# A change to a kernel

A Trainium2 kernel in raw Bass. Each change is traced through the code before it is run; then its result is given, and at the end why.

## The inputs

From the reference program:

~~~python
kernel_name = 'mk_gnn_resnorm_d4_gnn_r32_e3b3e5'
~~~

The reference program's inputs, by name, type and shape:

~~~text
x: float32 [3125, 64]
src: int32 [103125]
dst: int32 [103125]
edge_type_8: int32 [103125]
node_vec1: float32 [3125, 1]
L0_gnn_W1_out: float32 [64, 64]
L0_gnn_W1_back: float32 [64, 64]
L0_gnn_W2_out: float32 [64, 64]
L0_gnn_W2_back: float32 [64, 64]
L1_gnn_W1: float32 [128, 128]
L1_gnn_b1: float32 [128]
L1_gnn_W2: float32 [128, 64]
L1_gnn_b2: float32 [64]
L2_gnn_l1_wq: float32 [64, 128]
L2_gnn_l1_bq: float32 [128]
L2_gnn_l1_wk: float32 [64, 128]
L2_gnn_l1_bk: float32 [128]
L2_gnn_l1_wv: float32 [64, 128]
L2_gnn_l1_bv: float32 [128]
L2_gnn_l1_ws: float32 [64, 64]
L2_gnn_l1_bs: float32 [64]
L2_gnn_l2_wq: float32 [64, 128]
L2_gnn_l2_bq: float32 [128]
L2_gnn_l2_wk: float32 [64, 128]
L2_gnn_l2_bk: float32 [128]
L2_gnn_l2_wv: float32 [64, 128]
L2_gnn_l2_bv: float32 [128]
L2_gnn_l2_ws: float32 [64, 64]
L2_gnn_l2_bs: float32 [64]
L3_gnn_weight: float32 [2, 8, 64, 64]
L3_gnn_root: float32 [2, 64, 64]
L3_gnn_bias: float32 [2, 64]
~~~

## The kernel

This version passes the check below. Parts that the changes do not touch are left out, as marked.

~~~python
import concourse.bass as bass
from concourse import mybir
from concourse.alu_op_type import AluOpType as ALU
from contextlib import ExitStack, contextmanager
import itertools
F32 = mybir.dt.float32
I32 = mybir.dt.int32
I16 = mybir.dt.int16
F16 = mybir.dt.float16
BF16 = mybir.dt.bfloat16
ACT = mybir.ActivationFunctionType
AX = mybir.AxisListType
ds = bass.ds
P = 128
N = 3125
E = 103125
D = 64
NREL = 8
W = -(-N // P)
NP = W * P
TAIL = N - (W - 1) * P
T = -(-E // P)
CH = -(-T // P)
NT = CH * P
# ... lines 25 to 30 stand in the diff
BW = 3
NB = -(-W // BW)
MAXR = -(-NP // 8)
MINR = 6
# ... lines 35 to 38 left out
class Own:
    def __init__(self, eng, sem):
        self.eng, self.sem, self.base, self.n = eng, sem, 0, 0
    def at(self, base):
        self.base, self.n = base, 0
    def did(self, ins):
        ins.then_inc(self.sem, 1)
        self.n += 1
    def wait(self):
        self.eng.wait_ge(self.sem, self.base + self.n)
    def do(self, ins):
        self.did(ins)
        self.wait()
def wait_alone(eng, sem, value, passed):
    eng.wait_ge(sem, value)
    eng.sem_inc(passed, 1)
class Kept:
    def __init__(self, nc):
        self.nc, self.sems = nc, []
    def sem(self, name):
        self.sems.append(self.nc.alloc_semaphore(name))
        return self.sems[-1]
# ... lines 61 to 65 left out
def allocate(nc, ctx):
    k = Kept(nc)
    def sb(name, shape, dt):
        return ctx.enter_context(nc.sbuf_tensor(name, shape, dt))
    k.ident = sb("ident", [P, P], F32)
    k.identb = sb("identb", [P, P], BF16)
    k.iota_p = sb("iota_p", [P, P], F32)
    k.wbase = sb("wbase", [P, W], F32)
    k.src_t = sb("src_t", [P, NT], F32)
    k.dst_t = sb("dst_t", [P, NT], F32)
    k.msg_row = sb("msg_row", [P, NT], I32)
    k.type_hot = sb("type_hot", [P, NT, NREL], BF16)
    k.x = sb("x", [P, W, D], F32)
    k.vec = sb("vec", [P, W], F32)
    k.cnt8 = sb("cnt8", [P, W, NREL], F32)
# ... lines 81 to 84 left out
    k.tri = sb("tri", [P, P], F32)
    k.t_min = sb("t_min", [P, CH], F32)
    k.t_max = sb("t_max", [P, CH], F32)
    k.cnt_windows = NP // 32
# ... lines 89 to 97 stand in the diff
    k.a = nc.dram_tensor("count_panels", [W, P, W, P], BF16).ap()
    k.q = nc.dram_tensor("edge_q", [NP, 2 * D], F32).ap()
    k.h = nc.dram_tensor("rel_h", [NREL * NP, D], F32).ap()
    return k
def allocate_convolution(nc, ctx, k):
    sb = lambda n, s, d: ctx.enter_context(nc.sbuf_tensor(n, s, d))
# ... lines 104 to 106 left out
def allocate_edges(nc, ctx, k):
    sb = lambda n, s, d: ctx.enter_context(nc.sbuf_tensor(n, s, d))
    k.p = sb("p", [P, W, 2 * D], F32)
def allocate_attention(nc, ctx, k):
    sb = lambda n, s, d: ctx.enter_context(nc.sbuf_tensor(n, s, d))
# ... lines 112 to 143 stand in the diff
        arrays = (src, dst, edge_type)
        @block.sync
        def _(sp):
            sp.wait_ge(blank, 5)
# ... lines 148 to 156 left out
            sp.dma_start(k.x[0:TAIL, W - 1, :], x[(W - 1) * P:N, :]).then_inc(loaded, 16)
            sp.dma_start(k.vec[:, 0:W - 1],
# ... lines 159 to 169 stand in the diff
            pool.memset(raw[0][:, CH - 1, :], 0).then_inc(blank, 1)
            pool.memset(raw[1][:, CH - 1, :], int(NO_NODE)).then_inc(blank, 1)
            pool.memset(raw[2][:, CH - 1, :], 0).then_inc(blank, 1)
            pool.memset(k.x[:, W - 1, :], 0.0).then_inc(blank, 1)
            pool.memset(k.vec[:, W - 1:W], 0.0).then_inc(blank, 1)
# ... lines 175 to 177 left out
            own.wait()
            for m in (k.ident, k.identb):
                pool.affine_select(out=m[:, :], in_=m[:, :], compare_op=ALU.not_equal, fill=1.0, base=0,
                                   pattern=[[-1, P]], channel_multiplier=1).then_inc(consts, 1)
            pool.affine_select(out=k.tri[:, :], in_=k.tri[:, :], compare_op=ALU.is_gt, fill=0.0, base=0,
                               pattern=[[1, P]], channel_multiplier=-1).then_inc(consts, 1)
            pool.iota(k.iota_p[:, :], pattern=[[1, P]], base=0, channel_multiplier=0,
# ... lines 185 to 196 stand in the diff
            v.wait_ge(loaded, 16 * 13)
# ... lines 198 to 205 stand in the diff
            v.wait_ge(kept, 3)
            own.do(v.scalar_tensor_tensor(rowf[:, :], typ[:, :], float(NP), k.src_t[:, :], ALU.mult, ALU.add))
# ... lines 208 to 247 stand in the diff
            for j in range(3):
                pe.wait_ge(floats, j + 1)
# ... lines 250 to 270 stand in the diff
        sem = lambda n: k.sem(f"{name}_{n}")
        lo = sb("lo", [count, 1], F32)
        hi = sb("hi", [count, 1], F32)
        hit = sb("hit", [count, NT], F32)
        place = sb("place", [count, NT], F32)
        bound = sb("bound", [count, 4], F32)
# ... lines 277 to 282 stand in the diff
            sem, ("consts", "spread", "own", "iterated", "before", "tabled", "stored"))
        block = ctx.enter_context(nc.Block())
        @block.gpsimd
        def _(pool):
            pool.iota(lo[:, :], pattern=[[0, 1]], base=0, channel_multiplier=nodes,
                      allow_small_or_imprecise_dtypes=True).then_inc(consts, 1)
            pool.iota(hi[:, :], pattern=[[0, 1]], base=nodes - 1, channel_multiplier=nodes,
                      allow_small_or_imprecise_dtypes=True).then_inc(consts, 1)
            pool.iota(place[:, :], pattern=[[1, NT]], base=0, channel_multiplier=0,
                      allow_small_or_imprecise_dtypes=True).then_inc(consts, 1)
        @block.tensor
        def _(pe):
            for j, t in enumerate((k.t_max, k.t_min)):
# ... lines 296 to 298 left out
                last.then_inc(spread, 1)
            pe.wait_ge(iterated, 1)
            pe.matmul(before_ps[:, 0:1], k.tri[0:count, 0:count], nf[:, 0:1], start=True,
                      stop=True).then_inc(before, 1)
        @block.vector
# ... lines 304 to 312 stand in the diff
            own.do(v.scalar_tensor_tensor(hit[:, :], place[:, :], -float(NT), hit[:, :], ALU.add, ALU.mult))
            own.do(v.tensor_reduce(bound[:, 0:1], hit[:, :], AX.X, ALU.min))
            own.do(v.tensor_scalar(bound[:, 0:1], bound[:, 0:1], float(NT), None, ALU.add))
# ... lines 316 to 334 left out
        def _(sp):
            sp.wait_ge(tabled, 1)
            sp.dma_start(table[:, :], row[:, :]).then_inc(stored, 16)
            sp.wait_ge(stored, 16)
            sp.dma_start(row_out[:, :, :], table.rearrange("(a w) c -> a w c", a=1)).then_inc(stored, 16)
            sp.wait_ge(stored, 32)
def load_row(eng, row, bounds):
    regs = [eng.alloc_register(f"row_{next(_serial)}") for _ in bounds]
    eng.load(regs, row)
    out = []
    for reg, (lo, hi) in zip(regs, bounds):
        kept = eng.alloc_register(f"row_{next(_serial)}")
# ... lines 347 to 354 stand in the diff
        sem = lambda n: k.sem(f"cnt_{n}")
        SETS = 4
        FIX = k.cnt_fixed
        WC = k.cnt_windows
        LO = NP // 4
# ... lines 360 to 365 left out
        here = [sb(f"here{u}", [P, P], I16) for u in range(SETS)]
        now = [sb(f"now{u}", [P, FIX, 2], F32) for u in range(SETS)]
# ... lines 368 to 372 left out
        rows = [sb(f"rows{u}", [P, LO], BF16) for u in range(SETS)]
# ... lines 374 to 376 left out
        ps = [ctx.enter_context(nc.psum_tensor(f"cnt_ps{u}", [P, 2 * CUT], F32)) for u in range(SETS)]
        iotas, own_v, ready, laid, hots, used, more_hots, more_used, copied, folded = map(
            sem, ("iotas", "own", "ready", "laid", "hots", "used", "more_hots", "more_used", "copied", "folded"))
        stored = [sem(f"stored{u}") for u in range(SETS)]
        passed = [sem(f"passed{e}") for e in range(3)]
        block = ctx.enter_context(nc.Block())
# ... lines 383 to 389 left out
        def _(pool):
            for t, step, base, part in ((iota_l, 1, 0, 0), (iota_k, 1, 0, 0), (kbase, P, 0, 0),
                                        (fold_i, -4, 4 * 96, 1)):
                pool.iota(t[:, :], pattern=[[step, t.shape[1]]], base=base, channel_multiplier=part,
                          allow_small_or_imprecise_dtypes=True).then_inc(iotas, 1)
# ... lines 395 to 511 left out
        sem = lambda n: k.sem(n)
        ps = ctx.enter_context(nc.psum_tensor(f"{name}_ps", [D, 7 * CUT], F32))
        turned, copied = sem(f"{name}_turned"), sem(f"{name}_copied")
        block = ctx.enter_context(nc.Block())
        @block.tensor
        def _(pe):
            for s, (c, wd) in enumerate(SLICES):
                for j in range(wd // P):
                    w = c // P + j
                    last = pe.transpose(ps[:, w * P:(w + 1) * P], source[:, w, :], k.ident[:, :])
                last.then_inc(turned, 1)
        @block.scalar
        def _(act):
            for s, (c, wd) in enumerate(SLICES):
                act.wait_ge(turned, s + 1)
                act.activation(k.xt[0:D, c:c + wd], ps[:, c:c + wd], func).then_inc(copied, 1)
        @block.vector
        def _(v):
            v.memset(k.xt[D:D + 1, :], 1.0)
def conv_features(nc, k, w_out, w_back, name):
    with ExitStack() as ctx:
        sb = lambda n, s, d: ctx.enter_context(nc.sbuf_tensor(f"{name}_{n}", s, d))
        sem = lambda n: k.sem(f"{name}_{n}")
# ... lines 535 to 541 left out
        ps = ctx.enter_context(nc.psum_tensor(f"{name}_ps", [P, 7 * CUT], F32))
        loaded, own_v, var_ok, std_ok, normed, products, copied = map(
            sem, ("loaded", "own", "var_ok", "std_ok", "normed", "products", "copied"))
        block = ctx.enter_context(nc.Block())
        @block.sync
        def _(sp):
            sp.dma_start(wt[:, 0:D], w_out[:, :]).then_inc(loaded, 16)
            sp.dma_start(wt[:, D:2 * D], w_back[:, :]).then_inc(loaded, 16)
# ... lines 550 to 578 left out
        def _(act):
            act.wait_ge(var_ok, 1)
            act.activation(std[:, :], mv[:, 1:2], ACT.Sqrt, bias=eps[:, 0:1]).then_inc(std_ok, 1)
            for s, (c, wd) in enumerate(SLICES):
                act.wait_ge(products, s + 1)
                act.activation(k.y[:, c // P:(c + wd) // P, :, :].rearrange("p w c d -> p (w c d)"),
                               ps[:, c:c + wd], ACT.Copy).then_inc(copied, 1)
# ... lines 586 to 596 left out
        sb = lambda n, s, d: ctx.enter_context(nc.sbuf_tensor(f"{name}_{n}", s, d))
        sem = lambda n: k.sem(f"{name}_{n}")
        rows = [sb(f"rows{u}", [P, NP], BF16) for u in range(2)]
# ... lines 600 to 602 left out
        zero = sb("zero", [P, CUT], BF16)
# ... lines 604 to 606 left out
        blank = sem("blank")
# ... lines 608 to 610 left out
        turned, copied, own_v, summed, read, panel_free = map(
            sem, ("turned", "copied", "own", "summed", "read", "panel_free"))
        block = ctx.enter_context(nc.Block())
# ... lines 614 to 621 left out
        def _(sp):
            def load(w, u):
                sp.wait_ge(summed, w + 1)
                sp.dma_start(rows[u][:, :], k.at[ds(w, 1), :, :].rearrange("w p n -> p (w n)")
                             ).then_inc(rows_in[u], 16)
                if not first:
                    sp.dma_start(panel[u][:, :, :], k.a[ds(w, 1), :, :, :].rearrange("w p k d -> p (w k) d")
                                 ).then_inc(panel_in[u], 16)
            windows(sp, load)
# ... lines 631 to 721 left out
        sb = lambda n, s, d: ctx.enter_context(nc.sbuf_tensor(f"{name}_{n}", s, d))
        sem = lambda n: k.sem(f"{name}_{n}")
        deg = sb("deg", [P, W], F32)
        root = sb("root", [P, W], F32)
        norm = sb("norm", [P, W], F32)
        own_v, deg_ok, root_ok = map(sem, ("own", "deg_ok", "root_ok"))
        block = ctx.enter_context(nc.Block())
# ... lines 729 to 743 left out
        def _(act):
            act.wait_ge(deg_ok, 1)
            act.activation(root[:, :], deg[:, :], ACT.Sqrt).then_inc(root_ok, 1)
def add_and_norm(nc, k, scale, name):
    with ExitStack() as ctx:
        sb = lambda n, s, d: ctx.enter_context(nc.sbuf_tensor(f"{name}_{n}", s, d))
        sem = lambda n: k.sem(f"{name}_{n}")
        mean = sb("mean", [P, W], F32)
# ... lines 752 to 754 left out
        own_v, var_ok, std_ok = map(sem, ("own", "var_ok", "std_ok"))
        block = ctx.enter_context(nc.Block())
# ... lines 757 to 773 left out
        def _(act):
            act.wait_ge(var_ok, 1)
            act.activation(var[:, :], var[:, :], ACT.Sqrt, bias=eps[:, 0:1], scale=1.0 / D).then_inc(std_ok, 1)
def edge_features(nc, k, w1, b1):
    with ExitStack() as ctx:
        sb = lambda n, s, d: ctx.enter_context(nc.sbuf_tensor(f"ef_{n}", s, d))
        sem = lambda n: k.sem(f"ef_{n}")
# ... lines 781 to 786 left out
        whole = sb("whole", [W, 1], I32)
        rounds = sb("rounds", [W, 1], F32)
        count = sb("count", [W, 1], F32)
        row = sb("row", [W, 4], I32)
        ps = [ctx.enter_context(nc.psum_tensor(f"ef_ps{u}", [P, CUT], F32)) for u in range(4)]
        pt = [ctx.enter_context(nc.psum_tensor(f"ef_pt{u}", [W, CUT], F32)) for u in range(3)]
        loaded, own_v, wt_ok, most_ok, most_t, products, kept, rounds_ok, before, row_ok, stored = map(
            sem, ("loaded", "own", "wt_ok", "most_ok", "most_t", "products", "kept", "rounds_ok", "before",
                  "row_ok", "stored"))
        block = ctx.enter_context(nc.Block())
        H = 2 * D
# ... lines 798 to 860 left out
        def _(act):
            for n, (w, m) in enumerate(PAIRS):
                act.wait_ge(products, n + 1)
                both = ps[n % 4][:, 0:m * 2 * H].rearrange("p (j a h) -> p j a h", j=m, a=2)
                act.activation(k.p[:, w:w + m, :], both[:, :, 0, :], ACT.Copy)
                act.activation(qs[:, w:w + m, :], both[:, :, 1, :], ACT.Copy).then_inc(kept, 1)
def edge_maxima(nc, k, w2, b2, narrow):
    with ExitStack() as ctx:
        name = "en" if narrow else "ew"
        sb = lambda n, s, d: ctx.enter_context(nc.sbuf_tensor(f"{name}_{n}", s, d))
        sem = lambda n: k.sem(f"{name}_{n}")
        H = 2 * D
        F = 4
        SLOTS = 4
        RING = 2 * MAXR
        BLOCKS = [(c, min(BW * P, NP - c)) for c in range(0, NP, BW * P)]
        THIRD = -(-NB // 3)
        CW = 16 * NB if narrow else NP
        place = sb("place", [P, NP], I16)
# ... lines 880 to 884 left out
        first = sb("first", [P, W], F32)
        none = sb("none", [P, 8], F32)
        idx = sb("idx", [P, RING, 8], I32)
        now = [sb(f"now{u}", [P, F], I32) for u in range(SLOTS)]
        got = sb("got", [P, SLOTS, F, H], F32)
# ... lines 890 to 897 left out
        consts, found, raw_free, own_v, own_x, own_y, arrived, added, taken, now_ok, lined = map(
            sem, ("consts", "found", "raw_free", "own", "own_x", "own_y", "arrived", "added", "taken",
                  "now_ok", "lined"))
        gat = [sem(f"gat{u}") for u in range(SLOTS)]
        raw_in = sem("raw_in")
        outs = [sem(f"outs{u}") for u in range(2)]
        read = [sem(f"read{u}") for u in range(2)]
        passed = [sem(f"passed{e}") for e in range(4)]
        block = ctx.enter_context(nc.Block())
# ... lines 907 to 1029 left out
                def close(w, g):
                    own.at(g * 4 + w * 3 + (begun + 1))
                    own.do(v.tensor_tensor(best[:, :], best[:, :], b2s[:, :], ALU.add))
                    own.did(v.tensor_scalar(k.z[:, ds(w, 1), :].rearrange("p a d -> p (a d)"), best[:, :],
                                            has[:, ds(w, 1)], None, ALU.mult))
                    wait_alone(v, own_v, own.base + own.n, passed[1])
# ... lines 1036 to 1147 left out
def attention_features(nc, k, wq, bq, wk, bk, wv, bv, ws, bs, name):
    with ExitStack() as ctx:
        sb = lambda n, s, d: ctx.enter_context(nc.sbuf_tensor(f"{name}_{n}", s, d))
        sem = lambda n: k.sem(f"{name}_{n}")
        H = 2 * D
        KV = H + D
# ... lines 1154 to 1156 left out
        vs = [ctx.enter_context(nc.psum_tensor(f"{name}_vs{u}", [P, CUT], F32)) for u in range(4)]
        loaded, products, q_kept, k_kept, values, kept = map(
            sem, ("loaded", "products", "q_kept", "k_kept", "values", "kept"))
        block = ctx.enter_context(nc.Block())
        row = lambda b: b.rearrange("(a n) -> a n", a=1)
        VS = [(w, min(2, W - w)) for w in range(0, W, 2)]
        @block.sync
        def _(sp):
            for dst, src in ((wqk[0:D, 0, :], wq[:, :]), (wqk[D:D + 1, 0, :], row(bq)),
                             (wqk[0:D, 1, :], wk[:, :]), (wqk[D:D + 1, 1, :], row(bk)),
                             (wvs[0:D, 0:H], wv[:, :]), (wvs[D:D + 1, 0:H], row(bv)),
                             (wvs[0:D, H:KV], ws[:, :]), (wvs[D:D + 1, H:KV], row(bs))):
                sp.dma_start(dst, src).then_inc(loaded, 16)
# ... lines 1170 to 1196 left out
        def _(v):
            for s, (c, wd) in enumerate(SLICES):
                v.wait_ge(products, 2 * s + 2)
                v.tensor_copy(k.kt[:, c:c + wd], qk[2 + s % 2][:, 0:wd]).then_inc(k_kept, 1)
def attention(nc, k, name):
    with ExitStack() as ctx:
        sb = lambda n, s, d: ctx.enter_context(nc.sbuf_tensor(f"{name}_{n}", s, d))
        sem = lambda n: k.sem(f"{name}_{n}")
# ... lines 1205 to 1214 left out
        rows = [sb(f"rows{u}", [P, NP], BF16) for u in range(2)]
# ... lines 1216 to 1223 left out
        total = sb("total", [P, 2], F32)
# ... lines 1225 to 1236 left out
        turned, lined, summed, outed, backed, done, own_v, passed_v, passed_p, passed_e = map(
            sem, ("turned", "lined", "summed", "outed", "backed", "done", "own", "passed_v", "passed_p", "passed_e"))
        block = ctx.enter_context(nc.Block())
# ... lines 1240 to 1248 left out
            def load(w, u, out, landed):
                sp.dma_start(out[u][:, :], k.at[ds(w, 1), :, :].rearrange("w p n -> p (w n)")
                             ).then_inc(landed[u], 16)
            def both(w, u):
                sp.wait_ge(veiled, (w - 1) * NS + 2)
                load(w, u, no_row, mask_in)
                sp.wait_ge(weighed, (w - 1) * NC)
                load(w, u, rows, rows_in)
# ... lines 1257 to 1380 left out
        def _(v):
# ... lines 1382 to 1429 left out
            def window(w, u, following):
# ... lines 1431 to 1445 left out
                if more:
                    own.at((w + 1) * TOP + w * FINISH)
# ... lines 1448 to 1454 stand in the diff
        wt = sb("wt", [D + 1, NREL + 1, D], F32)
        hs = [sb(f"hs{u}", [P, NREL, D], F32) for u in range(4)]
# ... lines 1457 to 1464 stand in the diff
            sp.dma_start(wt[0:D, NREL, :], root[:, :]).then_inc(loaded, 16)
            sp.dma_start(wt[D:D + 1, NREL, :], bias.rearrange("(a n) -> a n", a=1)).then_inc(loaded, 16)
            table = k.h.rearrange("(r w p) d -> w p r d", r=NREL, p=P)
            for w in range(W):
                sp.wait_ge(kept, w + 1)
                sp.dma_start(table[w], hs[w % 4][:, :, :]).then_inc(stored[w % 4], 16)
            for u in range(4):
                sp.wait_ge(stored[u], 16 * len(range(u, W, 4)))
# ... lines 1473 to 1478 stand in the diff
        @block.tensor
        def _(pe):
            pe.wait_ge(loaded, 48)
            pe.wait_ge(blank, 1)
            for w in range(W):
# ... lines 1484 to 1487 left out
                at = k.xt[:, w * P:(w + 1) * P]
                pe.matmul(ps[w % 6][:, :], at, wt[:, 0:NREL, :].rearrange("p r d -> p (r d)"),
                          start=True, stop=True).then_inc(products, 1)
                pe.matmul(rs[w % 2][:, 0:D], at, wt[:, NREL, :], start=True, stop=True).then_inc(rooted, 1)
        @block.scalar
        def _(act):
            for w in range(W):
                act.wait_ge(products, w + 1)
                if w >= 4:
# ... lines 1497 to 1625 stand in the diff
        block = ctx.enter_context(nc.Block())
        @block.sync
        def _(sp):
            sp.dma_start(out[0:(W - 1) * P, :].rearrange("(w p) d -> p w d", p=P),
                         k.x[:, 0:W - 1, :]).then_inc(stored, 16)
            sp.dma_start(out[(W - 1) * P:N, :], k.x[0:TAIL, W - 1, :]).then_inc(stored, 16)
            sp.wait_ge(stored, 32)
def build(nc, x, src, dst, edge_type_8, node_vec1, *rest):
    weights, out = rest[:-1], rest[-1]
    with ExitStack() as ctx:
# ... lines 1636 to 1656 left out
        with ExitStack() as own:
            allocate_attention(nc, own, k)
            for n in range(2):
                turn_nodes(nc, k, k.z if n else k.x, ACT.Copy, f"a{n}t")
                attention_features(nc, k, *weights[8 + 8 * n:16 + 8 * n], f"a{n}f")
                attention(nc, k, f"a{n}s")
# ... lines 1663 to 1673 stand in the diff
        'L2_gnn_l1_wk', 'L2_gnn_l1_bk', 'L2_gnn_l1_wv', 'L2_gnn_l1_bv', 'L2_gnn_l1_ws', 'L2_gnn_l1_bs',
        'L2_gnn_l2_wq', 'L2_gnn_l2_bq', 'L2_gnn_l2_wk', 'L2_gnn_l2_bk', 'L2_gnn_l2_wv', 'L2_gnn_l2_bv',
# ... lines 1676 to 1691 left out
~~~

## The check

Each version is built for the chip and then run in the instruction-level simulator with its race detector on. The run must end, and the outputs must be finite and agree with the reference within bounds. A version can fail by a data race, a semaphore race, a deadlock, NaN or inf, wrong values, a read of memory that it has not written, or a refusal by the build. The simulator fills memory that was never written with NaN and refuses most reads of bytes that still belong to an earlier tile. The race detector takes semaphore waits and drains, with what follows from them, as order. Queue order serves between TensorE's matmuls and transposes, except in the row-tile case below; on another engine it does not order a compute instruction's write after an earlier compute instruction's read, whatever the distance. It also counts as data races, when nothing orders them, two engines on one PSUM bank and 32-partition quadrant, reads included; two matmuls from different row tiles of one tiling mode into one bank and quadrant; and two Pool instructions in which different Q7 cores both read or both write the same 16 partitions, the cores being counted from each operand's start partition. A wait on an engine's compute instruction covers its earlier compute instructions. Most reads of SBUF or PSUM bytes last written under another tensor's name are refused, padding included.

## Change 1, to the kernel above

~~~diff
--- before.py
+++ after.py
@@ -25,6 +25,8 @@
 FULL_T = E // P
 LAST_T = E - FULL_T * P
 G = 4
+NGR = -(-T // G)
+AHEAD = 4
 NO_NODE = 4000.0
 CUT = 512
 SLICES = [(c, min(CUT, NP - c)) for c in range(0, NP, CUT)]
@@ -89,9 +91,10 @@
     k.cnt_fixed = 8
     k.cnt_row = sb("cnt_row", [1, k.cnt_windows, 4], I32)
     k.cnt_spans = nc.dram_tensor("count_spans", [k.cnt_windows, 4], I32).ap()
-    k.table = nc.dram_tensor("window_table", [W, 4], I32).ap()
+    k.dst_rows = nc.dram_tensor("target_rows", [NT * P], I16).ap()
+    k.groups = sb("groups", [1, NGR, 2], I32)
+    k.norm = sb("norm", [P, NT], F32)
     k.rounds = nc.dram_tensor("neighbour_rounds", [W, 4], I32).ap()
-    k.table_row = sb("table_row", [1, W, 4], I32)
     k.rounds_row = sb("rounds_row", [1, W, 4], I32)
     k.ways = nc.dram_tensor("neighbour_ways", [1, 4], I32).ap()
     k.at = nc.dram_tensor("count_rows", [W, P, NP], BF16).ap()
@@ -112,32 +115,25 @@
     k.qt = sb("qt", [P, NP], F32)
     k.kt = sb("kt", [P, NP], F32)
     k.va = sb("va", [P, W, 2 * D], F32)
+def allocate_relations(nc, ctx, k):
+    sb = lambda n, s, d: ctx.enter_context(nc.sbuf_tensor(n, s, d))
+    k.nodes = sb("nodes", [P, NP], F32)
+    k.node_of = sb("node_of", [P, W], F32)
+    k.inv_parts = sb("inv_parts", [P, W, NREL, 3], BF16)
 def prepare(nc, k, x, src, dst, edge_type, node_vec1):
     with ExitStack() as ctx:
         sb = lambda n, s, d: ctx.enter_context(nc.sbuf_tensor(n, s, d))
         sem = lambda n: k.sem(n)
         raw = [sb(f"raw{j}", [P, CH, P], I32) for j in range(3)]
         rawf = [sb(f"rawf{j}", [P, CH, P], F32) for j in range(3)]
-        idt = sb("idt", [W, NT], F32)
         t_min, t_max = k.t_min, k.t_max
-        hit = sb("hit", [W, NT], F32)
-        hit2 = sb("hit2", [W, NT], F32)
-        wlo = sb("wlo", [W, 1], F32)
-        whi = sb("whi", [W, 1], F32)
-        bound = sb("bound", [W, 4], F32)
-        back = sb("back", [W, 1], F32)
-        ni = sb("ni", [W, 1], I32)
-        nf = sb("nf", [W, 1], F32)
-        row = sb("row", [W, 4], I32)
+        dst16 = sb("dst16", [P, CH, P], I16)
         typ = sb("typ", [P, NT], F32)
         rowf = sb("rowf", [P, NT], F32)
         tp = [ctx.enter_context(nc.psum_tensor(f"tp{j}", [P, 2 * CUT], F32)) for j in range(3)]
-        bc = ctx.enter_context(nc.psum_tensor("bc", [W, CUT], F32))
         blank, loaded, consts, floats, turned, kept = map(
             sem, ("blank", "loaded", "consts", "floats", "turned", "kept"))
-        own_v, mins, spread, taken, nits, before, tabled, stored = map(
-            sem, ("prep_own", "mins", "spread", "taken", "nits", "before", "tabled", "stored"))
-        pads, own_p = sem("pads"), sem("prep_own_p")
+        own_v, whole, stored, own_p = map(sem, ("prep_own", "whole", "stored", "prep_own_p"))
         block = ctx.enter_context(nc.Block())
         head = (CH - 1) * P * P
         full = FULL_T - (CH - 1) * P
@@ -159,11 +155,9 @@
                          node_vec1[0:(W - 1) * P, :].rearrange("(w p) a -> p (w a)", p=P),
                          allow_slow_non_contiguous=True).then_inc(loaded, 16)
             sp.dma_start(k.vec[0:TAIL, W - 1:W], node_vec1[(W - 1) * P:N, :]).then_inc(loaded, 16)
-            sp.wait_ge(tabled, 1)
-            sp.dma_start(k.table[:, :], row[:, :]).then_inc(stored, 16)
+            sp.wait_ge(whole, 1)
+            sp.dma_start(k.dst_rows.rearrange("(c p j) -> p c j", p=P, j=P), dst16[:, :, :]).then_inc(stored, 16)
             sp.wait_ge(stored, 16)
-            sp.dma_start(k.table_row[:, :, :], k.table.rearrange("(a w) c -> a w c", a=1)).then_inc(stored, 16)
-            sp.wait_ge(stored, 32)
         @block.gpsimd
         def _(pool):
             own = Own(pool, own_p)
@@ -185,12 +179,6 @@
                       allow_small_or_imprecise_dtypes=True).then_inc(consts, 1)
             pool.iota(k.wbase[:, :], pattern=[[P, W]], base=0, channel_multiplier=0,
                       allow_small_or_imprecise_dtypes=True).then_inc(consts, 1)
-            pool.iota(wlo[:, :], pattern=[[0, 1]], base=0, channel_multiplier=P,
-                      allow_small_or_imprecise_dtypes=True).then_inc(consts, 1)
-            pool.iota(whi[:, :], pattern=[[0, 1]], base=P - 1, channel_multiplier=P,
-                      allow_small_or_imprecise_dtypes=True).then_inc(consts, 1)
-            pool.iota(idt[:, :], pattern=[[1, NT]], base=0, channel_multiplier=0,
-                      allow_small_or_imprecise_dtypes=True).then_inc(consts, 1)
         @block.vector
         def _(v):
             own = Own(v, own_v)
@@ -198,8 +186,9 @@
             for j in range(3):
                 v.tensor_copy(rawf[j][:, :, :], raw[j][:, :, :]).then_inc(floats, 1)
             v.wait_ge(floats, 2)
-            v.tensor_reduce(t_min[:, :], rawf[1][:, :, :], AX.X, ALU.min).then_inc(mins, 1)
-            v.tensor_reduce(t_max[:, :], rawf[1][:, :, :], AX.X, ALU.max).then_inc(mins, 1)
+            v.tensor_copy(dst16[:, :, :], rawf[1][:, :, :]).then_inc(whole, 1)
+            v.tensor_reduce(t_min[:, :], rawf[1][:, :, :], AX.X, ALU.min)
+            v.tensor_reduce(t_max[:, :], rawf[1][:, :, :], AX.X, ALU.max)
             for j, out in enumerate((k.src_t, k.dst_t, typ)):
                 v.wait_ge(turned, j + 1)
                 v.tensor_copy(out[:, :], tp[j][:, 0:NT]).then_inc(kept, 1)
@@ -208,40 +197,6 @@
             own.did(v.tensor_copy(k.msg_row[:, :], rowf[:, :]))
             for r in range(NREL):
                 own.did(v.tensor_scalar(k.type_hot[:, :, r], typ[:, :], float(r), None, ALU.is_equal))
-            v.wait_ge(consts, 8)
-            for c in range(2):
-                cols = slice(c * CUT, min((c + 1) * CUT, NT))
-                wd = cols.stop - cols.start
-                v.wait_ge(spread, 1 + c)
-                own.do(v.tensor_scalar(hit[:, cols], bc[:, 0:wd], whi[:, 0:1], None, ALU.is_le))
-                v.sem_inc(taken, 1)
-            for c in range(2):
-                cols = slice(c * CUT, min((c + 1) * CUT, NT))
-                wd = cols.stop - cols.start
-                v.wait_ge(spread, 3 + c)
-                own.do(v.tensor_scalar(hit2[:, cols], bc[:, 0:wd], wlo[:, 0:1], None, ALU.is_ge))
-                v.sem_inc(taken, 1)
-            own.do(v.tensor_tensor(hit[:, :], hit[:, :], hit2[:, :], ALU.mult))
-            own.do(v.scalar_tensor_tensor(hit2[:, :], idt[:, :], 1.0, hit[:, :], ALU.add, ALU.mult))
-            own.did(v.tensor_reduce(bound[:, 1:2], hit2[:, :], AX.X, ALU.max))
-            own.do(v.scalar_tensor_tensor(hit[:, :], idt[:, :], -float(NT), hit[:, :], ALU.add, ALU.mult))
-            own.do(v.tensor_reduce(bound[:, 0:1], hit[:, :], AX.X, ALU.min))
-            own.do(v.tensor_scalar(bound[:, 0:1], bound[:, 0:1], float(NT), None, ALU.add))
-            own.do(v.tensor_tensor(bound[:, 0:1], bound[:, 0:1], bound[:, 1:2], ALU.min))
-            own.do(v.tensor_tensor(bound[:, 2:3], bound[:, 1:2], bound[:, 0:1], ALU.subtract))
-            own.do(v.tensor_scalar(bound[:, 2:3], bound[:, 2:3], float(G - 1), float(3 * G - 1), ALU.add, ALU.max))
-            own.do(v.tensor_copy(ni[:, :], bound[:, 2:3]))
-            own.do(v.tensor_scalar(ni[:, :], ni[:, :], G.bit_length() - 1, None, ALU.arith_shift_right))
-            own.do(v.tensor_copy(nf[:, :], ni[:, :]))
-            v.sem_inc(nits, 1)
-            own.did(v.tensor_copy(row[:, 0:1], bound[:, 0:1]))
-            own.did(v.memset(row[:, 3:4], 0))
-            own.do(v.tensor_scalar(back[:, :], bound[:, 0:1], -float(NT), None, ALU.add))
-            own.did(v.scalar_tensor_tensor(row[:, 1:2], nf[:, :], float(G), bound[:, 0:1], ALU.mult, ALU.add))
-            v.wait_ge(before, 1)
-            own.do(v.scalar_tensor_tensor(row[:, 2:3], bc[:, 0:1], float(G), back[:, :],
-                                          ALU.mult, ALU.subtract))
-            v.sem_inc(tabled, 1)
         @block.tensor
         def _(pe):
             pe.wait_ge(consts, 1)
@@ -250,21 +205,6 @@
                 for c in range(CH):
                     last = pe.transpose(tp[j][:, c * P:(c + 1) * P], rawf[j][:, c, :], k.ident[:, :])
                 last.then_inc(turned, 1)
-            pe.wait_ge(mins, 2)
-            n = 0
-            for t in (t_min, t_max):
-                for cs in (range(0, 4), range(4, CH)):
-                    if n:
-                        pe.wait_ge(taken, n)
-                    for c in cs:
-                        o = (c - cs.start) * P
-                        last = pe.matmul(bc[:, o:o + P], t[:, c:c + 1].broadcast_to([P, W]), k.ident[:, :],
-                                         start=True, stop=True)
-                    last.then_inc(spread, 1)
-                    n += 1
-            pe.wait_ge(nits, 1)
-            pe.wait_ge(consts, 8)
-            pe.matmul(bc[:, 0:1], k.tri[0:W, 0:W], nf[:, 0:1], start=True, stop=True).then_inc(before, 1)
 def span_tables(nc, k, name, count, nodes, step, least, fixed, table, row_out):
     with ExitStack() as ctx:
         sb = lambda n, s, d: ctx.enter_context(nc.sbuf_tensor(f"{name}_{n}", s, d))
@@ -277,6 +217,7 @@
         ni = sb("ni", [count, 1], I32)
         nf = sb("nf", [count, 1], F32)
         row = sb("row", [count, 4], I32)
+        ends = sb("ends", [1, NGR, 2], F32)
         bc = [ctx.enter_context(nc.psum_tensor(f"{name}_bc{j}", [count, 2 * CUT], F32)) for j in range(2)]
         before_ps = ctx.enter_context(nc.psum_tensor(f"{name}_before", [count, CUT], F32))
         consts, spread, own_v, iterated, before, tabled, stored = map(
@@ -304,9 +245,15 @@
         def _(v):
             own = Own(v, own_v)
             v.wait_ge(consts, 3)
-            v.wait_ge(spread, 1)
+            v.wait_ge(spread, 2)
+            for j, (op, limit, add) in enumerate(((ALU.max, N - 1, P), (ALU.min, N - 1, 0))):
+                of_group = bc[j][0:1, 0:NGR * G].rearrange("a (g j) -> a g j", j=G)
+                own.do(v.tensor_reduce(ends[:, :, 1 - j], of_group, AX.X, op))
+                own.do(v.tensor_scalar(ends[:, :, 1 - j], ends[:, :, 1 - j], float(limit), float(add), ALU.min, ALU.add))
+            own.do(v.tensor_copy(k.groups[:, :, :], ends[:, :, :]))
+            own.do(v.tensor_scalar(k.groups[:, :, :], k.groups[:, :, :], P.bit_length() - 1, None,
+                                   ALU.arith_shift_right))
             own.do(v.tensor_scalar(hit[:, :], bc[0][:, 0:NT], lo[:, 0:1], None, ALU.is_ge))
-            v.wait_ge(spread, 2)
             own.do(v.scalar_tensor_tensor(hit[:, :], bc[1][:, 0:NT], hi[:, 0:1], hit[:, :], ALU.is_le, ALU.mult))
             own.do(v.scalar_tensor_tensor(bc[0][:, 0:NT], place[:, :], 1.0, hit[:, :], ALU.add, ALU.mult))
             own.did(v.tensor_reduce(bound[:, 1:2], bc[0][:, 0:NT], AX.X, ALU.max))
@@ -347,8 +294,10 @@
         eng.reg_alu(kept, reg, lo, ALU.max)
         out.append(eng.snap(kept, min_val=lo, max_val=hi))
     return out
-def window_tiles(eng, k, w):
-    return load_row(eng, k.table_row[:, ds(w, 1), 0:3].rearrange("a w c -> a (w c)"), ((0, T), (2 * G, T + 2 * G), (NT - T, NT + W * (T + 2 * G))))
+def group_windows(eng, k, g, count):
+    bounds = ((0, W - 1), (1, W)) * count
+    found = load_row(eng, k.groups[:, ds(g, count), :].rearrange("a g c -> a (g c)"), bounds)
+    return list(zip(found[0::2], found[1::2]))
 def count_edges(nc, k):
     with ExitStack() as ctx:
         sb = lambda n, s, d: ctx.enter_context(nc.sbuf_tensor(f"cnt_{n}", s, d))
@@ -1448,7 +1397,7 @@
                     find_top(w + 1, 1 - u)
             windows(v, window)
             finish(W - 1, (W - 1) % 2, W * TOP + (W - 1) * FINISH)
-def relation_features(nc, k, weight, root, bias, name):
+def relation_features(nc, k, weight, root, bias, first, name):
     with ExitStack() as ctx:
         sb = lambda n, s, d: ctx.enter_context(nc.sbuf_tensor(f"{name}_{n}", s, d))
         sem = lambda n: k.sem(f"{name}_{n}")
@@ -1457,8 +1406,17 @@
         ps = [ctx.enter_context(nc.psum_tensor(f"{name}_ps{u}", [P, CUT], F32)) for u in range(6)]
         rs = [ctx.enter_context(nc.psum_tensor(f"{name}_rs{u}", [P, CUT], F32)) for u in range(2)]
         loaded, blank, products, kept, rooted = map(sem, ("loaded", "blank", "products", "kept", "rooted"))
+        own_v = sem("own")
         stored = [sem(f"stored{u}") for u in range(4)]
+        inv = sb("inv", [P, W, NREL], F32)
         block = ctx.enter_context(nc.Block())
+        @block.gpsimd
+        def _(pool):
+            if first:
+                pool.iota(k.nodes[:, :], pattern=[[1, NP]], base=0, channel_multiplier=0,
+                          allow_small_or_imprecise_dtypes=True)
+                pool.iota(k.node_of[:, :], pattern=[[P, W]], base=0, channel_multiplier=1,
+                          allow_small_or_imprecise_dtypes=True)
         @block.sync
         def _(sp):
             sp.dma_start(wt[0:D, 0:NREL, :], weight.rearrange("r d f -> d r f")).then_inc(loaded, 16)
@@ -1473,6 +1431,14 @@
         @block.vector
         def _(v):
             v.memset(wt[D:D + 1, 0:NREL, :], 0.0).then_inc(blank, 1)
+            if first:
+                own = Own(v, own_v)
+                own.do(v.tensor_scalar(inv[:, :, :], k.cnt8[:, :, :], 1.0, None, ALU.max))
+                own.do(v.reciprocal(inv[:, :, :], inv[:, :, :]))
+                for part in range(3):
+                    own.do(v.tensor_copy(k.inv_parts[:, :, :, part], inv[:, :, :]))
+                    if part < 2:
+                        own.do(v.tensor_tensor(inv[:, :, :], inv[:, :, :], k.inv_parts[:, :, :, part], ALU.subtract))
             for w in range(W):
                 v.wait_ge(rooted, w + 1)
                 v.tensor_copy(k.z[:, w, :], rs[w % 2][:, 0:D]).then_inc(blank, 1)
@@ -1497,129 +1463,161 @@
                     act.wait_ge(stored[w % 4], 16 * (w // 4))
                 act.activation(hs[w % 4][:, :, :].rearrange("p r d -> p (r d)"), ps[w % 6][:, :],
                                ACT.Copy).then_inc(kept, 1)
-def relation_sums(nc, k, name):
+def relation_sums(nc, k, first, name):
     with ExitStack() as ctx:
         sb = lambda n, s, d: ctx.enter_context(nc.sbuf_tensor(f"{name}_{n}", s, d))
         sem = lambda n: k.sem(f"{name}_{n}")
-        SLOTS = 2 * G
-        now = sb("now", [P, SLOTS], I32)
-        got = sb("got", [P, SLOTS, D], F32)
-        here = sb("here", [P, P], F32)
-        hot = sb("hot", [P, G, P], F32)
-        typed = [sb(f"typed{j}", [P, NREL, D], F32) for j in range(G)]
-        inv = sb("inv", [P, W, NREL], F32)
-        mean = sb("mean", [P, NREL, D], F32)
-        total = sb("total", [P, D], F32)
-        ps = ctx.enter_context(nc.psum_tensor(f"{name}_ps", [P, 2, CUT], F32))
-        gat = [sem(f"gat{j}") for j in range(SLOTS)]
-        passed = [sem(f"passed{e}") for e in range(3)]
-        now_ok, arrived, spread, multiplied, read, own_v = map(
-            sem, ("now_ok", "arrived", "spread", "multiplied", "read", "own"))
+        R3 = 3 * NREL
+        got = sb("got", [P, AHEAD, G, D], F32)
+        hot = sb("hot", [P, 2, G, P], F32)
+        zero = sb("zero", [P, CUT], BF16)
+        cols = [sb(f"cols{u}", [P, G * P], I16) for u in range(AHEAD)]
+        hot_t = sb("hot_t", [P, 2, G * P], BF16)
+        shares = sb("shares", [P, G, NREL, 3], F32)
+        sums = ctx.enter_context(nc.psum_tensor(f"{name}_sums", [P, 4 * CUT], F32))
+        look = [ctx.enter_context(nc.psum_tensor(f"{name}_look{u}", [P, CUT], F32)) for u in range(2)]
+        spare = ctx.enter_context(nc.psum_tensor(f"{name}_spare", [P, CUT], F32))
+        gat = [sem(f"gat{u}") for u in range(AHEAD)]
+        cols_in = [sem(f"cols_in{u}") for u in range(AHEAD)]
+        blank, made, used, taken, made_t, used_t, looked, normed, shared, ended = map(
+            sem, ("blank", "made", "used", "taken", "made_t", "used_t", "looked", "normed", "shared", "ended"))
         block = ctx.enter_context(nc.Block())
-        def last_place(eng):
-            _, end, place = window_tiles(eng, k, W - 1)
-            return end + place
-        @block.scalar
-        def _(act):
-            act.sem_inc(now_ok, NT)
-            with act.Fori(0, W) as w:
-                first, end, place = window_tiles(act, k, w)
-                with act.Fori(first, end, G) as t0:
-                    at = act.snap(t0 + place)
-                    half = act.snap(at // G % 2)
-                    for j in range(G):
-                        act.wait_ge(arrived, at + j + 1)
-                        act.activation(now[:, ds(half * G + j, 1)], k.msg_row[:, ds(t0 + j, 1)],
-                                       ACT.Copy).then_inc(now_ok, 1)
-            wait_alone(act, arrived, last_place(act) + SLOTS, passed[1])
-            act.sem_inc(now_ok, SLOTS)
+        BODY = NGR - NGR % AHEAD
+        def groups(eng, begin, both, last):
+            if first:
+                begin(0, 0, *group_windows(eng, k, 0, 1)[0])
+            with eng.Fori(0, BODY - AHEAD + 1, AHEAD) as g:
+                spans = group_windows(eng, k, g, AHEAD + 1)
+                for u in range(AHEAD):
+                    both(g + u, u, spans[u], spans[u + 1])
+                last(eng)
+            spans = group_windows(eng, k, BODY, NGR - BODY)
+            for u in range(NGR - BODY):
+                both(BODY + u, u, spans[u], spans[u + 1] if u + 1 < len(spans) else None)
         @block.gpsimd
         def _(pool):
-            with pool.Fori(NT, last_place(pool), SLOTS) as n:
-                for j in range(SLOTS):
-                    wait_alone(pool, spread, n + j + 1, passed[0])
-                    wait_alone(pool, now_ok, n + j + 1, passed[0])
+            for g in range(NGR):
+                u = g % AHEAD
+                if g >= AHEAD:
+                    pool.wait_ge(taken, g - AHEAD + 1)
+                for j in range(G):
+                    t = g * G + j
                     pool.indirect_dma_start(
-                        out=got[:, j, :], out_offset=None, in_=k.h[:, :],
-                        in_offset=bass.IndirectOffsetOnAxis(ap=now[:, j:j + 1], axis=0)).then_inc(gat[j], 16)
+                        out=got[:, u, j, :], out_offset=None, in_=k.h[:, :],
+                        in_offset=bass.IndirectOffsetOnAxis(ap=k.msg_row[:, t:t + 1], axis=0)).then_inc(gat[u], 16)
         @block.sync
         def _(sp):
-            sp.sem_inc(arrived, NT + SLOTS)
-            gathered = sp.alloc_register(f"{name}_gathered")
-            sp.reg_mov(gathered, 16)
-            with sp.Fori(NT, last_place(sp), SLOTS) as n:
-                here_ = sp.snap(gathered, min_val=16)
-                for j in range(SLOTS):
-                    sp.wait_ge(gat[j], here_)
-                    sp.sem_inc(arrived, 1)
-                sp.reg_add(gathered, gathered, 16)
+            if not first:
+                return
+            rows = k.dst_rows.rearrange("(g n) -> g n", n=G * P)
+            def load(g, u):
+                sp.wait_ge(normed, g + 1)
+                sp.dma_start(cols[u][:, :], rows[ds(g, 1), :].broadcast_to([P, G * P])).then_inc(cols_in[u], 16)
+            with sp.Fori(0, BODY - AHEAD + 1, AHEAD) as g:
+                for u in range(AHEAD):
+                    load(g + u, u)
+            for u in range(NGR - BODY):
+                load(BODY + u, u)
         @block.vector
         def _(v):
-            v.sem_inc(spread, NT + SLOTS)
-            own = Own(v, own_v)
-            own.do(v.tensor_scalar(inv[:, :, :], k.cnt8[:, :, :], 1.0, None, ALU.max))
-            own.do(v.reciprocal(inv[:, :, :], inv[:, :, :]))
-            begun = own.n
-            def tiles(t0, place):
-                at = v.snap(t0 + place)
-                half = v.snap(at // G % 2)
-                for j in range(G):
-                    if j % 2 == 0:
-                        v.wait_ge(multiplied, at + j + 2)
-                        v.tensor_tensor(hot[:, j:j + 2, :], here[:, :].unsqueeze(1).broadcast_to([P, 2, P]),
-                                        k.dst_t[:, ds(t0 + j, 2)].unsqueeze(2).broadcast_to([P, 2, P]),
-                                        ALU.is_equal)
-                    v.wait_ge(arrived, at + j + 1 + SLOTS)
-                    v.tensor_tensor(typed[j][:, :, :],
-                                    got[:, ds(half * G + j, 1), :].broadcast_to([P, NREL, D]),
-                                    k.type_hot[:, ds(t0 + j, 1), :].rearrange("p a r -> p (a r)")
-                                    .unsqueeze(2).broadcast_to([P, NREL, D]), ALU.mult).then_inc(spread, 1)
-            def finish(w, end_place, opened):
-                v.wait_ge(multiplied, end_place + G)
-                own.at(w * 4 + (begun + 1 + opened))
-                own.do(v.tensor_tensor(mean[:, :, :],
-                                       ps[:, ds(w % 2, 1), :].rearrange("p a (r d) -> p (a r) d", r=NREL),
-                                       inv[:, ds(w, 1), :].rearrange("p a r -> p (a r)")
-                                       .unsqueeze(2).broadcast_to([P, NREL, D]), ALU.mult))
-                v.sem_inc(read, 1)
-                own.do(v.tensor_reduce(total[:, :], mean[:, :, :].rearrange("p r d -> p d r"), AX.X, ALU.add))
-                z = k.z[:, ds(w, 1), :].rearrange("p a d -> p (a d)")
-                own.did(v.tensor_tensor(z, z, total[:, :], ALU.add))
-                wait_alone(v, own_v, own.base + own.n, passed[2])
-            def window(w, finish_before):
-                first, end, place = window_tiles(v, k, w)
-                if finish_before:
-                    v.wait_ge(spread, first + place + SLOTS)
-                own.at(w * 4 + (begun if not finish_before else begun - 3))
-                own.did(v.tensor_scalar(here[:, :], k.iota_p[:, :], k.wbase[:, ds(w, 1)], None, ALU.add))
-                wait_alone(v, own_v, own.base + own.n, passed[2])
-                tiles(first, place)
-                if finish_before:
-                    finish(w - 1, first + place, 1)
-                with v.Fori(first + G, end, G) as t0:
-                    tiles(t0, place)
-                return end + place
-            window(0, False)
-            with v.Fori(1, W - 1) as w:
-                window(w, True)
-            complete = window(W - 1, True)
-            finish(W - 1, complete, 0)
+            own = v.alloc_register(f"{name}_unit_v")
+            own_t = v.alloc_register(f"{name}_unit_t_v")
+            landed = v.alloc_register(f"{name}_landed")
+            v.reg_mov(own, 1)
+            v.reg_mov(own_t, 1)
+            v.reg_mov(landed, 16)
+            v.memset(zero[:, :], 0.0).then_inc(blank, 1)
+            v.sem_inc(used, 2)
+            v.sem_inc(used_t, 2)
+            def columns(g, u, lo, hi):
+                v.wait_ge(cols_in[u], v.snap(landed, min_val=16))
+                with v.Fori(lo, hi) as w:
+                    unit = v.snap(own_t, min_val=1)
+                    v.wait_ge(used_t, unit)
+                    v.tensor_scalar(hot_t[:, ds(unit % 2, 1), :].rearrange("p a n -> p (a n)"), cols[u][:, :],
+                                    k.node_of[:, ds(w, 1)], None, ALU.is_equal).then_inc(made_t, 1)
+                    v.reg_add(own_t, own_t, 1)
+            def share(g, u):
+                v.wait_ge(looked, g + 1)
+                v.tensor_tensor(shares[:, :, :, :],
+                                look[u % 2][:, 0:G * R3].rearrange("p (j r c) -> p j r c", j=G, r=NREL),
+                                k.type_hot[:, ds(g * G, G), :].unsqueeze(3).broadcast_to([P, G, NREL, 3]),
+                                ALU.mult).then_inc(shared, 1)
+                v.wait_ge(shared, g + 1)
+                v.tensor_reduce(k.norm[:, ds(g * G, G)], shares[:, :, :, :].rearrange("p j r c -> p j (r c)"),
+                                AX.X, ALU.add).then_inc(normed, 1)
+            def begin(g, u, lo, hi):
+                columns(g, u, lo, hi)
+                share(g, u)
+            def both(g, u, this, following):
+                if first and following is not None:
+                    if u == AHEAD - 1:
+                        v.reg_add(landed, landed, 16)
+                    columns(g + 1, (u + 1) % AHEAD, *following)
+                if first:
+                    v.wait_ge(normed, g + 1 + AHEAD)
+                with v.Fori(*this) as w:
+                    unit = v.snap(own, min_val=1)
+                    v.wait_ge(used, unit)
+                    for j in range(G):
+                        t = g * G + j
+                        last = v.tensor_scalar(hot[:, ds(unit % 2, 1), j, :].rearrange("p a n -> p (a n)"),
+                                               k.nodes[:, ds(w * P, P)], k.dst_t[:, ds(t, 1)], k.norm[:, ds(t, 1)],
+                                               ALU.is_equal, ALU.mult)
+                    last.then_inc(made, 1)
+                    v.reg_add(own, own, 1)
+                if first and following is not None:
+                    share(g + 1, u + 1)
+            groups(v, begin, both, lambda eng: None)
+            v.wait_ge(ended, 1)
+            v.tensor_tensor(k.z[:, :, :], k.z[:, :, :], sums[:, 0:W * D].rearrange("p (w d) -> p w d", d=D), ALU.add)
         @block.tensor
         def _(pe):
-            pe.sem_inc(multiplied, NT + G)
-            pe.sem_inc(read, 2)
-            def tiles(w, at, fresh):
-                for j in range(G):
-                    pe.wait_ge(spread, at + j + 1 + SLOTS)
-                    pe.matmul(ps[:, ds(w % 2, 1), :].rearrange("p a c -> p (a c)"), hot[:, j, :],
-                              typed[j][:, :, :].rearrange("p r d -> p (r d)"),
-                              start=fresh and j == 0, stop=True, skip_group_check=True).then_inc(multiplied, 1)
-            with pe.Fori(0, W) as w:
-                first, end, place = window_tiles(pe, k, w)
-                pe.wait_ge(read, w + 1)
-                tiles(w, pe.snap(first + place), True)
-                with pe.Fori(first + G, end, G) as t0:
-                    tiles(w, pe.snap(t0 + place), False)
+            own = pe.alloc_register(f"{name}_unit_p")
+            own_t = pe.alloc_register(f"{name}_unit_t_p")
+            gathered = pe.alloc_register(f"{name}_gathered")
+            pe.reg_mov(own, 1)
+            pe.reg_mov(own_t, 1)
+            pe.reg_mov(gathered, 16 * G)
+            pe.sem_inc(normed, AHEAD)
+            pe.wait_ge(blank, 1)
+            for b in range(4):
+                pe.matmul(sums[:, b * CUT:(b + 1) * CUT], zero[:, 0:P], zero[:, :], start=True, stop=True,
+                          skip_group_check=True)
+            def close(signal):
+                pe.matmul(spare[:, 0:NREL], zero[:, 0:P], zero[:, 0:NREL], start=True, stop=True,
+                          skip_group_check=True).then_inc(signal, 1)
+            def find(g, u, lo, hi):
+                pe.wait_ge(normed, g + (AHEAD - 1))
+                pe.matmul(look[u % 2][:, 0:G * R3], zero[:, 0:P], zero[:, 0:G * R3], start=True, stop=True,
+                          skip_group_check=True)
+                with pe.Fori(lo, hi) as w:
+                    unit = pe.snap(own_t, min_val=1)
+                    pe.wait_ge(made_t, unit)
+                    for j in range(G):
+                        last = pe.matmul(look[u % 2][:, j * R3:(j + 1) * R3],
+                                         hot_t[:, ds(unit % 2, 1), j * P:(j + 1) * P].rearrange("p a n -> p (a n)"),
+                                         k.inv_parts[:, ds(w, 1), :, :].rearrange("p a r c -> p (a r c)"),
+                                         start=False, stop=True, skip_group_check=True)
+                    last.then_inc(used_t, 1)
+                    pe.reg_add(own_t, own_t, 1)
+                close(looked)
+            def both(g, u, this, following):
+                if first and following is not None:
+                    find(g + 1, u + 1, *following)
+                pe.wait_ge(gat[u], pe.snap(gathered, min_val=16 * G))
+                with pe.Fori(*this) as w:
+                    unit = pe.snap(own, min_val=1)
+                    pe.wait_ge(made, unit)
+                    for j in range(G):
+                        last = pe.matmul(sums[:, ds(w * D, D)],
+                                         hot[:, ds(unit % 2, 1), j, :].rearrange("p a n -> p (a n)"),
+                                         got[:, u, j, :], start=False, stop=True, skip_group_check=True)
+                    last.then_inc(used, 1)
+                    pe.reg_add(own, own, 1)
+                close(taken)
+            groups(pe, find, both, lambda eng: eng.reg_add(gathered, gathered, 16 * G))
+            close(ended)
 def store_nodes(nc, k, out):
     with ExitStack() as ctx:
         stored = k.sem("out_stored")
@@ -1663,11 +1661,13 @@
             add_and_norm(nc, k, 1.0, "n2")
         k.clear_semaphores()
         weight, root, bias = weights[24:27]
-        for n in range(2):
-            turn_nodes(nc, k, k.z if n else k.x, ACT.Copy, f"r{n}t")
-            relation_features(nc, k, weight[n], root[n], bias[n], f"r{n}f")
-            relation_sums(nc, k, f"r{n}s")
-        add_and_norm(nc, k, 1.0, "n3")
+        with ExitStack() as own:
+            allocate_relations(nc, own, k)
+            for n in range(2):
+                turn_nodes(nc, k, k.z if n else k.x, ACT.Copy, f"r{n}t")
+                relation_features(nc, k, weight[n], root[n], bias[n], n == 0, f"r{n}f")
+                relation_sums(nc, k, n == 0, f"r{n}s")
+            add_and_norm(nc, k, 1.0, "n3")
         store_nodes(nc, k, out)
 _INS = ['x', 'src', 'dst', 'edge_type_8', 'node_vec1', 'L0_gnn_W1_out', 'L0_gnn_W1_back', 'L0_gnn_W2_out',
         'L0_gnn_W2_back', 'L1_gnn_W1', 'L1_gnn_b1', 'L1_gnn_W2', 'L1_gnn_b2', 'L2_gnn_l1_wq', 'L2_gnn_l1_bq',
~~~

### Trace

1. Hunks in order.
 - Constants: NGR and AHEAD added.
 - allocate: `table` and `table_row` go. `dst_rows` (DRAM I16), `groups` [1,NGR,2] and `norm` [P,NT] come.
 - allocate_relations: `nodes`, `node_of`, `inv_parts`.
 - prepare: the window table, its PSUM `bc` and its semaphores go; `dst16` and its store come.
 - prepare gpsimd: three iotas go. prepare vector and tensor: table arithmetic and matmuls go.
 - span_tables: `ends` and `k.groups` are computed from bc[0] and bc[1].
 - window_tiles becomes group_windows.
 - relation_features: `first`, two Pool iotas, `inv`, `inv_parts`.
 - relation_sums: rewritten with PSUM `sums`, `look`, `spare`, new rings and semaphores.
 - build: scope and arguments.

2. Numbers. N=3125, W=25, NP=3200, T=806, CH=7, NT=896, NGR=202, BODY=200, tail groups 200 and 201. The Fori(0,197,4) visits g=0..196. `ds(g, AHEAD + 1)` at 196 covers 196..200, below 202. Tiles reach 807, below 896.

3. prepare. Do any waits outlive the removed blocks? `mins`, `spread`, `taken`, `nits`, `before`, `tabled` lose both sides. `consts` drops from 8 to 5 increments, and the wait for 8 went with them; PE still waits 1. `loaded` is 13 DMAs, unchanged. `dst16` is copied after `v.wait_ge(floats, 2)`, so rawf[1] is complete; the value 4000 fits I16. SP waits `whole` 1, stores, and waits 16. `(c p j)` gives flat (c*128+p)*128+j, that is tile t times 128 plus edge. The transpose puts the same edge j on partition j, column t of dst_t. The two orders match. t_min and t_max carry no increment and are read only in later blocks.

4. groups. bc[0] holds t_max and bc[1] t_min, each matmul giving t[n,c] on every row. For j=0: max over four tiles, min with 3124, plus 128, into column 1; 3252>>7=25. For j=1: min, capped at 3124, into column 0, at most 24. The last group includes padded tiles 806 and 807 with 4000: the end caps to 25, and the start comes from real tiles. Both bounds agree with ((0,24),(1,25)), and lo<hi always. Could the reads race with PE? `v.wait_ge(spread, 2)` now precedes all of them, and every op is an `own.do`. Partition 0 of `bc` is legal for Vector; the I32 shift has the form the removed `ni` line used.

5. relation_features. Vector `inv` steps each wait on their predecessor. inv_parts is a three-way bf16 split: copy, subtract, copy, subtract, copy. All 3 parts of [P,25,8] are written. `blank` still rises 1 at the memset, then once per copy, so hidden PE waits keep their counts. The Pool iotas write `nodes` (0..3199 on each partition) and `node_of` (128w+p), read only in later blocks. PSUM 6+2 banks, as before.

6. Space. relation_sums PSUM: 4+2+1=7 banks. SBUF there is about 16 KiB plus nodes' 12.5 KiB, modest. The permanent growth is 3584+1616-400=4800 bytes per partition; the attention and edge phases carry it, and their totals cannot be formed because lines are left out.

7. cols ring. SP load(g) waits `normed >= g + 1`; PE pre-credits 4, so loads 0..3 go at once, and load 4 needs value 5, group 0 normed. That increment follows columns(0) on Vector, whose reads of cols[0] it covers. `landed`: begin waits 16 on cols_in[0]; both(3) raises it to 32, then columns(4,0) waits 32. At g=196 both(199) raises it to 16+50*16=816; cols_in[0]'s load for group 200 is its 51st, 816. Group 201 waits 816 on cols_in[1], also its 51st. Each semaphore has one DMA in flight, so the Trainium skill's DMA page warning on two DMAs sharing a semaphore is not met.

8. hot_t and look. Unit 1 and 2 pass on Vector's `sem_inc(used_t, 2)`; unit 3 needs PE's first increment, releasing slot 1. PE waits `made_t >= unit`. find(g) waits normed >= g+3: find(2) needs 5, group 0's reduce done, so look[0] has been read. Bank parity: u+1=4 gives 0, as does group 4. Vector reads one look bank while PE writes the other. The zero matmul with start=True clears and defines 96 columns, and the later ones accumulate, as the PSUM page states.

9. share. Is `shares` overwritten while the last reduce reads it? both(g) waits `normed >= g + 1 + AHEAD`, i.e. groups 0..g reduced, before share(g+1). The same wait protects `norm` before `hot` reads it. The reduce waits `shared >= g + 1`. The result is sum of parts of inv[dst] at the edge's type: 1/count. Pads match no node_of, so norm is 0.

10. Main product. hot [edge,node] = equal times norm; both pointer scalars are F32. The last of four writes increments `made`, which covers the earlier three. Slot reuse waits `used >= unit`. PE multiplies by got [edge,64] into sums at 64w; eight windows fill a bank exactly, so none crosses. The four zero matmuls come after `blank` 1 and set bits over all 512 columns, so start=False adds. bf16 and fp32 matmuls are full-array in one row tile.

11. Gathers. Group g puts 4 times 16 on gat[g%4]; PE waits 64, then 128 from g=4, and 64*51=3264 for both tail groups, the 51st fill. Pool refills after `taken >= g-3`, increment by the closing matmul after all reads of got. Pad rows index msg_row 0, valid.

12. Deadlock? Vector columns(g+1) pairs with PE find(g+1) before either enters main loop g. PE find(g+1) needs normed g+4, i.e. share(g-1), which Vector finishes at the end of both(g-1). PE meanwhile needs Vector's `made_t` and `made` and Pool's `gat`; SP and Pool depend on earlier groups. At the tail `following` is None for 201 on both engines. `first` False skips begin, find and SP consistently; `normed`'s extra 4 is not waited on. No cycle.

13. Mixed increments. `normed` is raised by PE, then Vector; Vector's first raise follows `looked`, after PE's sem_inc. `used` and `used_t` get PE increments only after Vector's made/made_t, later than its credit. All ordered.

14. End. Vector waits `ended` 1, then reads 1600 columns of sums, one PSUM input, adding into k.z. PE has nothing later.

15. Builder doubts: loading ten registers at once with ten bounded copies; the Trainium skill does not say how many registers exist. Hidden uses of `pads` or `table_row` cannot be seen; the 13-load count leaves no evident need for `pads`.

16. Weighing: no fault was found. The riskiest new access is the reuse of `look` and `shares`, closed by `pe.wait_ge(normed, g + (AHEAD - 1))` and `v.wait_ge(normed, g + 1 + AHEAD)`. The remaining risk is space or registers at build. The forecast is a pass.

Verdict before the run: it passes the check (chance of passing: 77 in 100).

### Result

The version was refused by the build.

~~~text
AssertionError: a register-held lhsT / LDWEIGHTS address is not supported with float32 operands
  line 1574, in relation_sums: @block.tensor
  line 1619, in _: groups(pe, find, both, lambda eng: eng.reg_add(gathered, gathered, 16 * G))
  line 1492, in groups: both(g + u, u, spans[u], spans[u + 1])
  line 1613, in both: last = pe.matmul(sums[:, ds(w * D, D)],
~~~

## Trying a fix

The build refuses a `float32` stationary operand at a register-held address. Its last frame is line 1613, the `sums` matmul in `both`. There `lhsT` is `hot[:, ds(unit % 2, 1), j, :]`; `hot` is F32 and `unit` is a snap of register `own`. The change introduced this slot index, where the removed matmul read `hot[:, j, :]`. The register in the output `sums[:, ds(w * D, D)]` is not what the message names, and `got[:, u, j, :]` is static. In `find`, `hot_t` has the same index but is BF16, so it may stay. A repair that keeps `hot` in F32 needs static `lhsT` addresses and still ordered reuse. The loop over `w` has a run-time length, so the parity of `unit` cannot be a Python number. The four tiles `j` can form the ring instead, each signalled separately; F32 values stay exact.

~~~diff
--- before.py
+++ after.py
@@ -1470,5 +1470,5 @@
         R3 = 3 * NREL
         got = sb("got", [P, AHEAD, G, D], F32)
-        hot = sb("hot", [P, 2, G, P], F32)
+        hot = sb("hot", [P, G, P], F32)
         zero = sb("zero", [P, CUT], BF16)
         cols = [sb(f"cols{u}", [P, G * P], I16) for u in range(AHEAD)]
@@ -1528,5 +1528,5 @@
             v.reg_mov(landed, 16)
             v.memset(zero[:, :], 0.0).then_inc(blank, 1)
-            v.sem_inc(used, 2)
+            v.sem_inc(used, G)
             v.sem_inc(used_t, 2)
             def columns(g, u, lo, hi):
@@ -1559,12 +1559,11 @@
                 with v.Fori(*this) as w:
                     unit = v.snap(own, min_val=1)
-                    v.wait_ge(used, unit)
                     for j in range(G):
                         t = g * G + j
-                        last = v.tensor_scalar(hot[:, ds(unit % 2, 1), j, :].rearrange("p a n -> p (a n)"),
-                                               k.nodes[:, ds(w * P, P)], k.dst_t[:, ds(t, 1)], k.norm[:, ds(t, 1)],
-                                               ALU.is_equal, ALU.mult)
-                    last.then_inc(made, 1)
-                    v.reg_add(own, own, 1)
+                        v.wait_ge(used, unit + j)
+                        v.tensor_scalar(hot[:, j, :],
+                                        k.nodes[:, ds(w * P, P)], k.dst_t[:, ds(t, 1)], k.norm[:, ds(t, 1)],
+                                        ALU.is_equal, ALU.mult).then_inc(made, 1)
+                    v.reg_add(own, own, G)
                 if first and following is not None:
                     share(g + 1, u + 1)
@@ -1609,11 +1608,10 @@
                 with pe.Fori(*this) as w:
                     unit = pe.snap(own, min_val=1)
-                    pe.wait_ge(made, unit)
                     for j in range(G):
-                        last = pe.matmul(sums[:, ds(w * D, D)],
-                                         hot[:, ds(unit % 2, 1), j, :].rearrange("p a n -> p (a n)"),
-                                         got[:, u, j, :], start=False, stop=True, skip_group_check=True)
-                    last.then_inc(used, 1)
-                    pe.reg_add(own, own, 1)
+                        pe.wait_ge(made, unit + j)
+                        pe.matmul(sums[:, ds(w * D, D)], hot[:, j, :],
+                                  got[:, u, j, :], start=False, stop=True,
+                                  skip_group_check=True).then_inc(used, 1)
+                    pe.reg_add(own, own, G)
                 close(taken)
             groups(pe, find, both, lambda eng: eng.reg_add(gathered, gathered, 16 * G))
~~~

Every F32 `lhsT` address is now static. For tile number T from 0, both waits ask T + 1: `made` then covers write T, and `used`, credited with 4, covers matmul T - 4, the last reader of that slot. Both registers advance by 4 per window on both engines. `hot` shrinks by 2048 bytes per partition. The sums `unit + j` may need registers, and later build or race faults could have been hidden, so a pass is likely but not sure. Chance of passing: 70 in 100.

The patched version passed the check.

The pass confirms the refusal is gone and that `made` and `used`, counted per tile, order the reuse of `hot` for the simulator; the patched version was not run on a chip. The patch cures the fault and keeps the F32 product. It gives up half the ring: Vector may run four tiles ahead of PE instead of eight. `hot_t` keeps its register-held slot in BF16 and passes, so no other printed place needs mending.

## Why change 1 failed

The rule is the message's own: this builder takes no register-held stationary address with float32 operands. Register-held addresses outside it, as the pass shows, include the PSUM output `sums[:, ds(w * D, D)]` and the BF16 `hot_t`. Before the change the static `hot[:, j, :]` protected the product, whose only register-held operand was its PSUM output.

On a chip. The build refuses this version, so no program exists and nothing reaches a chip.

The trace in hindsight. Step 10 is where the fault was missed. It follows slot reuse, banks and written bits, and clears the scalars with "both pointer scalars are F32", but never asks how the stationary operand is addressed. Legality was assumed from shape and memory alone, though the F32 declaration of `hot` and its `ds(unit % 2, 1)` index were both printed. Step 8 passes over the same form on `hot_t`, which BF16 excuses.

Step 15 put the builder risk on register counts, and step 16 put the remaining risk on space or registers. Neither run bears that out: the patched version, with its added `unit + j` waits, builds. Step 13 treats the mixed increments briefly, and the patched version, which keeps those semaphores and plain waits, passes. The recounted numbers of steps 2, 6, 7 and 11 hold.

Step 12 has one index wrong: `find(g + 1)` does need `normed` at g+4, which is `share(g-1)`, but `both(g)` ends with `share(g + 1, u + 1)`, so Vector finishes `share(g-1)` at the end of both(g-2), not both(g-1). The slip has no bearing on the refusal. No second fault showed.

To carry over. When a change makes a matmul's stationary operand slot depend on a register, check that operand's dtype: this builder refuses a register-held lhsT address with float32 operands, while the BF16 form in the same kernel got past it.
